# A change to a kernel

A Trainium2 kernel in raw Bass. Each change is traced through the code before it is run; then its result is given, and at the end why.

## The inputs

From the reference program:

~~~python
kernel_name = 'mk_macaron_d1_jaxref_r8_e05bc9'
~~~

The reference program's inputs, by name, type and shape:

~~~text
L0_attn_x: float32 [2, 1024, 128]
L0_attn_Wq: float32 [128, 1024]
L0_attn_Wk: float32 [128, 1024]
L0_attn_Wv: float32 [128, 1024]
L0_attn_W_pre_th: float32 [16, 16]
L0_attn_W_post_th: float32 [16, 16]
L0_attn_mem_k: float32 [16, 4, 64]
L0_attn_mem_v: float32 [16, 4, 64]
L0_attn_head_scale_params: float32 [1, 16, 1, 1]
L0_attn_Wg: float32 [128, 1024]
L0_attn_bg: float32 [1024]
L0_attn_Wo: float32 [1024, 128]
L0_ffn_w_gate: float32 [352, 128]
L0_ffn_w_up: float32 [352, 128]
L0_ffn_w_down: float32 [128, 352]
~~~

## The kernel

This version passes the check below. Parts that the changes do not touch are left out, as marked.

~~~python
from contextlib import ExitStack
import concourse.bass as bass
from concourse import mybir
ALU = mybir.AluOpType
ACT = mybir.ActivationFunctionType
F32 = mybir.dt.float32
BF16 = mybir.dt.bfloat16
U32 = mybir.dt.uint32
AX_X = mybir.AxisListType.X
P = 128
BANK = 512
NEG = -3.0e38
GONE = -3.39e38
LN_EPS = 1e-5
# ... lines 15 to 20 stand in the diff
    step = -(-width // (4 * n)) * 4
    return [(a, min(step, width - a)) for a in range(0, width, step)]
def chunks(width):
    return [(a, min(P, width - a)) for a in range(0, width, P)]
class Counter:
    def __init__(self, engine, sem):
        self.engine, self.sem, self.n = engine, sem, 0
    def link(self, instruction):
        self.n += 1
        instruction.then_inc(self.sem, 1)
        self.engine.wait_ge(self.sem, self.n)
def quantise_scale(link, v, src, amax, scale, rscale):
    link(v.tensor_reduce(amax, src, AX_X, ALU.max, apply_absolute_value=True))
    link(v.tensor_scalar(scale, amax, 1.0 / 6.0, 1e-12, ALU.mult, ALU.max))
    link(v.reciprocal(rscale, scale))
def quantise_levels(link, v, a, level, tmp):
    link(v.tensor_scalar(level, a, 5.0, 2.0, ALU.is_gt, ALU.mult))
    link(v.scalar_tensor_tensor(out=level, in0=a, scalar=3.5, in1=level, op0=ALU.is_gt, op1=ALU.add))
    link(v.scalar_tensor_tensor(out=level, in0=a, scalar=2.5, in1=level, op0=ALU.is_gt, op1=ALU.add))
    link(v.tensor_scalar(tmp, a, 1.75, None, ALU.is_gt))
    for mid in (1.25, 0.75, 0.25):
# ... lines 42 to 48 stand in the diff
    DH = HD // H
    MEM = mem_k.shape[0]
    I = w_gate.shape[0]
    NT = N // P
    PAIRS = H // 2
    J = N + MEM
    UNITS = N // 64
    G = 8
    KC = len(chunks(J))
    BLK_X = D // QBLOCK
    BLK_H = I // QBLOCK
    HB = 4
    ICH = chunks(I)
    assert D == P and 2 * DH == P and H * G == P
    all_sems = []
    with ExitStack() as ctx:
        def sb(stack, name, shape, dt=F32):
            return stack.enter_context(nc.sbuf_tensor(name, shape, dt))
        def ps(stack, name, shape, dt=F32):
            return stack.enter_context(nc.psum_tensor(name, shape, dt))
        def sem(name):
            s = nc.alloc_semaphore(name)
            all_sems.append(s)
# ... lines 72 to 77 stand in the diff
        mix_pre = sb(ctx, "mix_pre", [P, P])
        mix_post = sb(ctx, "mix_post", [P, P])
        row_sel = sb(ctx, "row_sel", [G, P], BF16)
        row_mask = sb(ctx, "row_mask", [G, G, 64], BF16)
        x_sb = sb(ctx, "x_sb", [P, NT, D])
        setup_weights(nc, ctx, sb, ps, sem, ident, mix_pre, mix_post, row_sel, row_mask, wpreT, wpostT,
                      w_gate, w_up, w_down, w_gu_dram, w_dn_dram, I, ICH, BLK_X, BLK_H, G, H)
        first_loop_sem = len(all_sems)
        def layer_norm(v, link, rows, stats, mv, std, rstd, xn, var_ready, std_ready):
            for t in rows:
                ins = v.bn_stats(stats[:, t, :], x_sb[:, t, :])
            link(ins)
            for t in rows:
                ins = v.bn_aggr(mv[:, t, :], stats[:, t, :])
            link(ins)
            v.tensor_scalar(std[:, :], mv[:, :, 1], LN_EPS, None, ALU.add).then_inc(var_ready, 1)
# ... lines 94 to 105 left out
                stats = sb(f, nm + "stats", [P, NT, 6])
                mv = sb(f, nm + "mv", [P, NT, 2])
# ... lines 108 to 118 left out
                scale = sb(f, nm + "scale", [P, HB * BLK_H])
# ... lines 120 to 266 left out
                        def turn(t):
                            if t >= 2:
                                pe.wait_ge(hqT_ready, t - 1)
                            else:
                                pe.wait_ge(xqT_ready, 2)
                            for c, (a0, m) in enumerate(ICH):
                                o = (t % HB) * I + a0
                                ins = te.transpose(tp[0:m, t % 2, c * P:(c + 1) * P], hq[:, o:o + m], ident[:, :])
                            ins.then_inc(hT_ready, 1)
# ... lines 276 to 288 left out
        def project(b, kT, v_sb):
            with ExitStack() as f:
# ... lines 291 to 429 left out
                def _(pe):
                    te = nc.tensor
                    pe.wait_ge(xn_ready, 1)
                    for t in range(NT):
                        ins = te.transpose(turned[:, t // 4, (t % 4) * P:(t % 4 + 1) * P], xn[:, t, :], ident[:, :])
                        if t % 4 == 3:
                            ins.then_inc(xnT_ready, 1)
# ... lines 437 to 447 left out
                    def turn(k):
                        kind, c, m = tiles[normed[k]]
                        pe.wait_ge(rows_ready, k + 1)
                        if k >= 2:
                            pe.wait_ge(turned_read, k - 1)
                        for p in range(PAIRS):
                            ins = te.transpose(turned[:, k % 2, p * P:p * P + m], rows_n[0:m, k % 2, p * P:(p + 1) * P],
                                               ident[0:m, 0:m])
                        ins.then_inc(turned_ready, 1)
                    for n, (kind, c, m) in enumerate(tiles):
                        if n >= 2:
                            slot_free(n - 2)
                        for s in range(2):
                            o = proj[0:m, n % 2, s * BANK:(s + 1) * BANK]
                            if kind == "g":
                                ins = te.matmul(o, w[3][:, c * P:(c + 1) * P], xT[:, MEM + s * BANK:MEM + (s + 1) * BANK],
                                                start=True, stop=True)
                                continue
                            a0 = c * P + (MEM if kind == "q" else 0)
                            mem = kind != "q" and c == 0
                            wt = w["vkq".index(kind)][:, s * BANK:(s + 1) * BANK]
                            ins = te.matmul(o, xT[:, a0:a0 + m], wt, start=True, stop=not mem)
                            if mem:
                                rows = (memv if kind == "v" else memk)[:, s * BANK:(s + 1) * BANK]
                                ins = te.matmul(o, ident[0:MEM, 0:P], rows, start=False, stop=True)
                        ins.then_inc(proj_ready, 1)
                        if n in order and order[n] >= 1:
                            turn(order[n] - 1)
                        if n == normed[-1]:
# ... lines 477 to 513 stand in the diff
                post_ready = sem("a_post_ready")
                at_ready = sem("a_at_ready")
                at_copied = sem("a_at_copied")
                at_done = sem("a_at_done")
                pv_ready = sem("a_pv_ready")
                gated = sem("a_gated")
                o_ready = sem("a_o_ready")
                added = sem("a_added")
# ... lines 522 to 680 stand in the diff
                    made, mixes, turned = [0], [0], [0]
                    def scores(u, p):
                        if p == 0:
                            pe.wait_ge(q_in, 32 * (u + 1))
                        for a0, n in pieces(width[u]):
                            if made[0] >= 2:
                                pe.wait_ge(qk_staged, made[0] - 1)
                            te.matmul(qk_ps[:, made[0] % 2, 0:n], q_diag[:, p, :], kT[:, p, a0:a0 + n],
                                      start=True, stop=True).then_inc(qk_ready, 1)
# ... lines 690 to 699 stand in the diff
                                pe.wait_ge(mix_copied, mixes[0] - 1)
                            lo = max(diag, a0)
                            masked = lo < a0 + n
                            o = mix_ps[:, mixes[0] % 2, :]
                            ins = te.matmul(o[:, 0:n], mix_pre[:, :], regrouped[:, t % SLOTS, a0:a0 + n],
                                            start=True, stop=not masked)
                            if masked:
                                ins = te.matmul(o[:, lo - a0:n], row_sel[:, :], row_mask[:, g, lo - diag:a0 + n - diag],
# ... lines 708 to 737 stand in the diff
                        if u >= 1:
# ... lines 739 to 763 stand in the diff
                kT = sb(kv, "kT", [P, PAIRS, J])
                v_sb = sb(kv, "v_sb", [P, KC, HD])
                project(b, kT, v_sb)
                attention(b, kT, v_sb)
            ffn(b, 1)
            nc.clear_and_free_semaphores(all_sems[first_loop_sem:])
            nc.all_engine_barrier()
def setup_weights(nc, ctx, sb, ps, sem, ident, mix_pre, mix_post, row_sel, row_mask, wpreT, wpostT,
                  w_gate, w_up, w_down, w_gu_dram, w_dn_dram, I, ICH, BLK_X, BLK_H, G, H):
    NCH = len(ICH)
    with ExitStack() as f:
        nat = sb(f, "s_nat", [P, 3 * NCH, P])
        amax = sb(f, "s_amax", [P, 3 * NCH * 8])
        scale = sb(f, "s_scale", [P, 3 * NCH * 8])
# ... lines 778 to 786 left out
        zeroed = sem("s_zeroed")
        pool_step = sem("s_pool_step")
# ... lines 789 to 795 left out
        turned = sem("s_turned")
        copied = sem("s_copied")
# ... lines 798 to 800 left out
        def _(sp):
            sp.wait_ge(zeroed, 3)
            for k, src in enumerate((w_gate, w_up)):
                for c, (a0, m) in enumerate(ICH):
                    sp.dma_start(nat[0:m, NCH * k + c, :], src[a0:a0 + m, :]).then_inc(loaded, 16)
            sp.dma_start(nat[:, 2 * NCH:3 * NCH, :].rearrange("p c k -> p (c k)")[:, 0:I], w_down).then_inc(loaded, 16)
            with nc.allow_non_contiguous_dma(reason="two 16 x 16 matrices, spread over the diagonals of 8 x 8 blocks"):
                for dst, src in ((mix_pre, wpreT), (mix_post, wpostT)):
                    for i in range(G):
                        sp.dma_start(dst[i:P:G, i:P:G], src).then_inc(mixes_in, 16)
# ... lines 811 to 817 left out
        def _(pool):
# ... lines 819 to 829 left out
            g.affine_select(out=row_mask[:, :, :], in_=row_mask[:, :, :], compare_op=ALU.is_ge, fill=NEG, base=0,
                            pattern=[[1, G], [-1, 64]], channel_multiplier=8).then_inc(consts, 1)
        @block.vector
        def _(dve):
            v = nc.vector
            steps = Counter(dve, dve_step)
            v.memset(nat[:, :, :], 0.0).then_inc(zeroed, 1)
            steps.link(v.memset(mix_pre[:, :], 0.0))
            v.memset(mix_post[:, :], 0.0).then_inc(zeroed, 1)
# ... lines 839 to 842 left out
            v.tensor_tensor(xs[:, :].rearrange("p (n e) -> p n e", e=QBLOCK), n3,
                            rscale[:, :].unsqueeze(2).to_broadcast([P, nb, QBLOCK]), ALU.mult).then_inc(scaled, 1)
# ... lines 845 to 849 left out
            v.tensor_tensor(wqz[:, :], level[:, :], sign[:, :], ALU.mult).then_inc(quantised, 1)
        @block.scalar
        def _(act):
# ... lines 853 to 855 left out
            a.activation(sign[:, :], xs[:, :], ACT.Sign).then_inc(mag_ready, 1)
            act.wait_ge(zeroed, 3)
            for k in range(2):
                act.wait_ge(turned, k + 1)
                a.activation(wT[:, k, 0:I], tp[:, k, 0:I], ACT.Copy).then_inc(copied, 1)
            act.wait_ge(turned, 3)
            a.activation(wT[:, 2, 0:(NCH - 1) * P], tp[:, 2, 0:(NCH - 1) * P], ACT.Copy)
            r = ICH[-1][1]
            a.activation(wT[0:r, 2, (NCH - 1) * P:], tp[0:r, 2, (NCH - 1) * P:NCH * P], ACT.Copy).then_inc(copied, 1)
        @block.tensor
        def _(pe):
            te = nc.tensor
            pe.wait_ge(quantised, 1)
            pe.wait_ge(consts, 3)
            for k in range(2):
                for c, (a0, m) in enumerate(ICH):
                    o = (NCH * k + c) * P
                    ins = te.transpose(tp[:, k, a0:a0 + m], wqz[0:m, o:o + P], ident[0:m, 0:m])
                ins.then_inc(turned, 1)
            for c, (a0, m) in enumerate(ICH):
# ... lines 876 to 881 stand in the diff
    from concourse import mybir as _mybir
    from concourse.bass_utils import run_bass_kernel_spmd as _run
    a = {k.replace("L0_attn_", "").replace("L0_ffn_", ""): _np.ascontiguousarray(v) for k, v in inputs.items()}
    heads, mem, dh = a["mem_k"].shape
    laid = {
        "x": a["x"], "wq": a["Wq"], "wk": a["Wk"], "wv": a["Wv"],
        "wpreT": _np.ascontiguousarray(a["W_pre_th"].T), "wpostT": _np.ascontiguousarray(a["W_post_th"].T),
        "mem_k": _np.ascontiguousarray(a["mem_k"].transpose(1, 0, 2).reshape(mem, heads * dh)),
        "mem_v": _np.ascontiguousarray(a["mem_v"].transpose(1, 0, 2).reshape(mem, heads * dh)),
# ... lines 891 to 896 stand in the diff
        arrays[f"in_{name}_dram"] = arr
        args.append(nc.dram_tensor(f"in_{name}_dram", arr.shape, _mybir.dt.from_np(arr.dtype), kind="ExternalInput").ap())
    args.append(nc.dram_tensor("out_0_dram", a["x"].shape, _mybir.dt.float32, kind="ExternalOutput").ap())
    macaron_kernel(nc, *args)
    r = _run(nc, [arrays], core_ids=[0])
    return r.results[0]["out_0_dram"]
~~~

## The check

Each version is built for the chip and then run in the instruction-level simulator with its race detector on. The run must end, and the outputs must be finite and agree with the reference within bounds. A version can fail by a data race, a semaphore race, a deadlock, NaN or inf, wrong values, a read of memory that it has not written, or a refusal by the build. The simulator fills memory that was never written with NaN and refuses most reads of bytes that still belong to an earlier tile. The race detector takes semaphore waits and drains, with what follows from them, as order. Queue order serves between TensorE's matmuls and transposes, except in the row-tile case below; on another engine it does not order a compute instruction's write after an earlier compute instruction's read, whatever the distance. It also counts as data races, when nothing orders them, two engines on one PSUM bank and 32-partition quadrant, reads included; two matmuls from different row tiles of one tiling mode into one bank and quadrant; and two Pool instructions in which different Q7 cores both read or both write the same 16 partitions, the cores being counted from each operand's start partition. A wait on an engine's compute instruction covers its earlier compute instructions. Most reads of SBUF or PSUM bytes last written under another tensor's name are refused, padding included.

## Change 1, to the kernel above

~~~diff
--- before.py
+++ after.py
@@ -15,6 +15,10 @@
 NORM_EPS = 1e-12
 TOPK = 64
 QK_SCALE = 10.0
+DIRECT_UNITS = 2
+AIM = 55
+DAMPING = 0.7
+SAMPLE = 256
 QBLOCK = 16
 def pieces(width):
     n = -(-width // BANK)
@@ -42,7 +46,7 @@
         link(v.scalar_tensor_tensor(out=tmp, in0=a, scalar=mid, in1=tmp, op0=ALU.is_gt, op1=ALU.add))
     link(v.scalar_tensor_tensor(out=level, in0=tmp, scalar=0.5, in1=level, op0=ALU.mult, op1=ALU.add))
 def macaron_kernel(nc, x, wq, wk, wv, wpreT, wpostT, mem_k, mem_v, head_scale, wg, bg, wo,
-                   w_gate, w_up, w_down, out):
+                   w_gate, w_up, w_down, z_table, step_table, out):
     B, N, D = x.shape
     H = wpreT.shape[0]
     HD = wq.shape[1]
@@ -72,6 +76,7 @@
             return s
         q_dram = nc.dram_tensor("q_scratch", (UNITS, P, PAIRS, 64), F32, kind="Internal").ap()
         gate_dram = nc.dram_tensor("gate_scratch", (P, PAIRS, N), F32, kind="Internal").ap()
+        s_dram = nc.dram_tensor("score_scratch", (2, PAIRS, P, N + MEM), F32, kind="Internal").ap()
         w_gu_dram = nc.dram_tensor("w_gu_scratch", (P, 2 * I), F32, kind="Internal").ap()
         w_dn_dram = nc.dram_tensor("w_dn_scratch", (P, len(ICH), P), F32, kind="Internal").ap()
         ident = sb(ctx, "ident", [P, P])
@@ -477,37 +482,69 @@
                             turn(len(normed) - 1)
         def attention(b, kT, v_sb):
             with ExitStack() as f:
+                SLOTS = 5
+                MIXED, PROBS, SMALL = 5, 3, 4
+                AT_SLOTS = KC + 4
                 q_diag = sb(f, "a_q_diag", [P, PAIRS, P])
                 gate_u = sb(f, "a_gate_u", [P, PAIRS, 64])
-                o_gated = sb(f, "a_o_gated", [P, PAIRS, 64])
                 w_o = sb(f, "a_w_o", [P, PAIRS, D])
                 stage = sb(f, "a_stage", [P, 2, J])
-                SLOTS = 12
                 regrouped = sb(f, "a_regrouped", [P, SLOTS, J])
-                mixed = sb(f, "a_mixed", [P, 3, J])
-                probs = sb(f, "a_probs", [P, 3, J])
-                attnT = sb(f, "a_attnT", [P, KC, H, 64])
-                top = sb(f, "a_top", [P, 2, TOPK])
-                negmax = sb(f, "a_negmax", [P, 2])
-                total = sb(f, "a_total", [P, 2])
-                rtotal = sb(f, "a_rtotal", [P, 2])
+                mixed = sb(f, "a_mixed", [P, MIXED, J])
+                probs = sb(f, "a_probs", [P, PROBS, J])
+                above = sb(f, "a_above", [P, 2, J], BF16)
+                unused = sb(f, "a_unused", [P, J], BF16)
+                attnT = sb(f, "a_attnT", [P, AT_SLOTS, H, 64])
+                top = sb(f, "a_top", [P, TOPK])
+                top16 = sb(f, "a_top16", [P, 16])
+                onehot = sb(f, "a_onehot", [P, 2, 16])
+                rank_iota = sb(f, "a_rank_iota", [P, 16])
+                ones = sb(f, "a_ones", [P, 1])
+                z_tab = sb(f, "a_z_tab", [P, UNITS * G])
+                step_tab = sb(f, "a_step_tab", [P, UNITS * G])
+                stats = sb(f, "a_stats", [P, SMALL, 6])
+                mv = sb(f, "a_mv", [P, SMALL, 2])
+                sigma = sb(f, "a_sigma", [P, SMALL])
+                negstep = sb(f, "a_negstep", [P, SMALL])
+                t0 = sb(f, "a_t0", [P, SMALL])
+                negt = sb(f, "a_negt", [P, 3, SMALL])
+                negt_short = sb(f, "a_negt_short", [P, SMALL], BF16)
+                base = sb(f, "a_base", [P, 2, SMALL])
+                signs = sb(f, "a_signs", [P, 3, SMALL])
+                rank = sb(f, "a_rank", [P, SMALL])
+                hit = sb(f, "a_hit", [P, SMALL])
+                kth = sb(f, "a_kth", [P, SMALL])
+                hits = sb(f, "a_hits", [1, SMALL], mybir.dt.int32)
+                negmax = sb(f, "a_negmax", [P, SMALL])
+                total = sb(f, "a_total", [P, SMALL])
+                rtotal = sb(f, "a_rtotal", [P, SMALL])
                 post = sb(f, "a_post", [P, 2, P])
                 qk_ps = ps(f, "a_qk_ps", [P, 2, BANK])
                 mix_ps = ps(f, "a_mix_ps", [P, 2, BANK])
                 at_ps = ps(f, "a_at_ps", [P, 2, BANK])
                 pv_ps = ps(f, "a_pv_ps", [P, PAIRS, 64])
                 o_ps = ps(f, "a_o_ps", [P, BANK])
-                wo_in = sem("a_wo_in")
+                hits_ps = o_ps[0:1, 2 * P:2 * P + 1]
+                consts_in = sem("a_consts_in")
                 zeroed = sem("a_zeroed")
                 q_in = sem("a_q_in")
                 gate_in = sem("a_gate_in")
                 dve_step = sem("a_dve_step")
+                pool_step = sem("a_pool_step")
                 qk_ready = sem("a_qk_ready")
                 qk_staged = sem("a_qk_staged")
-                moved = [[sem(f"a_moved{h}{s}") for s in range(2)] for h in range(3)]
+                written = [sem(f"a_written{k}") for k in range(2)]
+                gathered = [sem(f"a_gathered{k}") for k in range(SLOTS)]
                 mix_ready = sem("a_mix_ready")
                 mix_copied = sem("a_mix_copied")
-                top_ready = sem("a_top_ready")
+                max_ready = sem("a_max_ready")
+                spread_ready = sem("a_spread_ready")
+                threshold = [sem(f"a_threshold{k}") for k in range(3)]
+                counted = [sem(f"a_counted{k}") for k in range(3)]
+                rank_ready = sem("a_rank_ready")
+                kth_ready = sem("a_kth_ready")
+                hits_ready = sem("a_hits_ready")
+                hits_copied = sem("a_hits_copied")
                 exp_ready = sem("a_exp_ready")
                 probs_ready = sem("a_probs_ready")
                 rtotal_ready = sem("a_rtotal_ready")
@@ -522,159 +559,310 @@
                 width = [MEM + 64 * (u + 1) for u in range(UNITS)]
                 npiece = [len(pieces(wd)) for wd in width]
                 T = UNITS * G
+                FIRST = DIRECT_UNITS * G
                 def qk_count(u, p):
                     return sum(npiece[:u]) * PAIRS + npiece[u] * (p + 1)
                 def mix_count(t):
                     return sum(npiece[:t // G]) * G + npiece[t // G] * (t % G + 1)
+                slot0 = [sum(len(chunks(wd)) for wd in width[:u]) for u in range(UNITS)]
+                def at_slot(u, c):
+                    return (slot0[u] + c) % AT_SLOTS
                 def banks(u):
-                    full = [c for c in chunks(width[u]) if c[1] == P]
-                    rest = [c for c in chunks(width[u]) if c[1] < P]
-                    return [full[a:a + 4] for a in range(0, len(full), 4)] + [[c] for c in rest]
+                    out, cs = [], chunks(width[u])
+                    for c, (a0, m) in enumerate(cs):
+                        if out and len(out[-1]) < 4 and m == P and at_slot(u, c) == at_slot(u, c - 1) + 1:
+                            out[-1].append((c, a0, m))
+                        else:
+                            out.append([(c, a0, m)])
+                    return out
                 nbank = [len(banks(u)) for u in range(UNITS)]
                 def at_count(t):
                     return sum(nbank[:t // G]) * G + nbank[t // G] * (t % G + 1)
                 def next_pairs(t):
                     u, g = divmod(t, G)
-                    return (u + 1, range(2 * (g - 4), 2 * (g - 4) + 2)) if g >= 4 and u + 1 < UNITS else (u, ())
+                    return (u + 1, range(2 * g, 2 * g + 2)) if g < 4 and u + 1 < UNITS else (u, ())
+                END = T + 4
+                def value_pairs(s):
+                    u, g = divmod(s, G)
+                    if s >= T:
+                        return UNITS - 1, range(PAIRS) if s == END else ()
+                    return u - 1, range(2 * (g - 4), 2 * (g - 4) + 2) if g >= 4 and u >= 1 else ()
+                def after_values(s, lag):
+                    if s == END + lag:
+                        return UNITS - 1
+                    u = (s - lag) // G - 1
+                    return u if (s - lag) % G == G - 1 and 0 <= u < UNITS - 1 else None
+                STEPS = END + 4
                 block = f.enter_context(nc.Block())
                 @block.sync
                 def _(sp):
-                    sp.dma_start(w_o[:, :, :], wo.rearrange("(a p) n -> p a n", p=P)).then_inc(wo_in, 16)
+                    sp.dma_start(w_o[:, :, :], wo.rearrange("(a p) n -> p a n", p=P)).then_inc(consts_in, 16)
+                    sp.dma_start(z_tab[:, :], z_table).then_inc(consts_in, 16)
+                    sp.dma_start(step_tab[:, :], step_table).then_inc(consts_in, 16)
                     sp.wait_ge(zeroed, 1)
-                    def load_gate(u):
-                        if u >= 1:
-                            sp.wait_ge(gated, u)
-                        sp.dma_start(gate_u[:, :, :], gate_dram[:, :, 64 * u:64 * u + 64]).then_inc(gate_in, 16)
-                    for u in range(UNITS):
+                    def load_queries(u):
                         if u >= 1:
                             sp.wait_ge(qk_ready, qk_count(u - 1, PAIRS - 1))
                         for k in range(2):
                             sp.dma_start(q_diag[64 * k:64 * k + 64, :, 64 * k:64 * k + 64],
                                          q_dram[u, 64 * k:64 * k + 64]).then_inc(q_in, 16)
+                    def load_gates(u):
                         if u >= 1:
-                            load_gate(u - 1)
-                        for p in range(PAIRS):
-                            sp.wait_ge(qk_staged, qk_count(u, p))
-                            for g in range(G):
-                                t = G * u + g
-                                if p == 0 and g % 4 == 0 and t // 4 >= 3:
-                                    sp.wait_ge(mix_ready, mix_count(4 * (t // 4 - 3) + 3))
-                                sp.dma_start(regrouped[16 * p:16 * p + 16, t % SLOTS, 0:width[u]],
-                                             stage[g:P:G, p % 2, 0:width[u]]).then_inc(
-                                                 moved[t // 4 % 3][p % 2], 16)
-                    load_gate(UNITS - 1)
+                            sp.wait_ge(o_ready, u)
+                        sp.dma_start(gate_u[:, :, :], gate_dram[:, :, 64 * u:64 * u + 64]).then_inc(gate_in, 16)
+                    def write_scores(u, p):
+                        sp.wait_ge(qk_staged, qk_count(u, p))
+                        sp.dma_start(s_dram[u % 2, p, :, 0:width[u]], stage[:, p % 2, 0:width[u]]).then_inc(
+                            written[p % 2], 16)
+                    def read_group(t):
+                        u, g = divmod(t, G)
+                        if g == 0:
+                            for k in range(2):
+                                sp.wait_ge(written[k], 64 * (u + 1))
+                        if t >= SLOTS:
+                            sp.wait_ge(mix_ready, mix_count(t - SLOTS))
+                        rows = s_dram[u % 2].rearrange("a (k g) j -> (a k) g j", g=G)
+                        sp.dma_start(regrouped[:, t % SLOTS, 0:width[u]], rows[:, g, 0:width[u]]).then_inc(
+                            gathered[t % SLOTS], 16)
+                    load_queries(0)
+                    load_gates(0)
+                    for p in range(PAIRS):
+                        write_scores(0, p)
+                    load_queries(1)
+                    for t in range(SLOTS - 1):
+                        read_group(t)
+                    for s in range(STEPS):
+                        u, todo = next_pairs(s) if s < T else (0, ())
+                        if len(todo):
+                            if todo[0] == 0 and u >= 2:
+                                sp.wait_ge(mix_ready, mix_count(G * (u - 1) - 1))
+                            for p in todo:
+                                write_scores(u, p)
+                        if s % G == 4 and s // G + 2 < UNITS:
+                            load_queries(s // G + 2)
+                        if s + SLOTS - 1 < T:
+                            read_group(s + SLOTS - 1)
+                        u = after_values(s, 2)
+                        if u is not None and u + 1 < UNITS:
+                            load_gates(u + 1)
                 @block.gpsimd
                 def _(pool):
-                    nc.gpsimd.memset(q_diag[:, :, :], 0.0).then_inc(zeroed, 1)
-                    for t in range(T):
-                        pool.wait_ge(rtotal_ready, t + 1)
-                        if t >= 2:
-                            pool.wait_ge(at_done, t - 1)
-                        nc.gpsimd.tensor_scalar(post[:, t % 2, :], mix_post[:, :], rtotal[:, t % 2:t % 2 + 1], None,
-                                                ALU.mult).then_inc(post_ready, 1)
+                    g = nc.gpsimd
+                    steps = Counter(pool, pool_step)
+                    steps.link(g.memset(q_diag[:, :, :], 0.0))
+                    g.memset(ones[:, :], 1.0)
+                    for r in range(16):
+                        ins = g.memset(rank_iota[:, r:r + 1], float(r))
+                    ins.then_inc(zeroed, 1)
+                    pool.wait_ge(consts_in, 48)
+                    def cell(x, t):
+                        return x[:, t % SMALL:t % SMALL + 1]
+                    def first_threshold(t):
+                        pool.wait_ge(spread_ready, t - FIRST + 1)
+                        steps.link(g.tensor_tensor(cell(negstep, t), cell(sigma, t), step_tab[:, t:t + 1], ALU.mult))
+                        steps.link(g.tensor_scalar(cell(t0, t), cell(sigma, t), z_tab[:, t:t + 1],
+                                                   mv[:, t % SMALL, 0:1], ALU.mult, ALU.add))
+                        g.tensor_scalar(cell(negt[:, 0], t), cell(t0, t), -1.0, None, ALU.mult).then_inc(threshold[0], 1)
+                        pool.wait_ge(threshold[0], t - FIRST + 1)
+                        steps.link(g.tensor_scalar(cell(base[:, 0], t), cell(negstep, t), float(width[t // G] - 2 * AIM),
+                                                   cell(negt[:, 0], t), ALU.mult, ALU.add))
+                    def second_threshold(t):
+                        pool.wait_ge(counted[0], t - FIRST + 1)
+                        g.tensor_scalar(cell(negt[:, 1], t), cell(signs[:, 0], t), cell(negstep, t),
+                                        cell(base[:, 0], t), ALU.mult, ALU.add).then_inc(threshold[1], 1)
+                        pool.wait_ge(threshold[1], t - FIRST + 1)
+                        steps.link(g.tensor_scalar(cell(base[:, 1], t), cell(negstep, t), float(width[t // G] - 2 * AIM),
+                                                   cell(negt[:, 1], t), ALU.mult, ALU.add))
+                    def third_threshold(t):
+                        pool.wait_ge(counted[1], t - FIRST + 1)
+                        steps.link(g.tensor_scalar(cell(negt_short, t), cell(signs[:, 1], t), cell(negstep, t),
+                                                   cell(base[:, 1], t), ALU.mult, ALU.add))
+                        g.tensor_copy(cell(negt[:, 2], t), cell(negt_short, t)).then_inc(threshold[2], 1)
+                    def rank_below(t):
+                        pool.wait_ge(counted[2], t - FIRST + 1)
+                        g.tensor_scalar(cell(rank, t), cell(signs[:, 2], t), -0.5, TOPK - 1 - 0.5 * width[t // G],
+                                        ALU.mult, ALU.add).then_inc(rank_ready, 1)
+                    for s in range(T + 3):
+                        if FIRST <= s - 1 < T:
+                            third_threshold(s - 1)
+                        if FIRST <= s < T:
+                            first_threshold(s)
+                        if FIRST <= s - 1 < T:
+                            rank_below(s - 1)
+                        if FIRST <= s < T:
+                            second_threshold(s)
+                        t = s - 3
+                        if t >= 0:
+                            pool.wait_ge(rtotal_ready, t + 1)
+                            if t >= 2:
+                                pool.wait_ge(at_done, t - 1)
+                            g.tensor_scalar(post[:, t % 2, :], mix_post[:, :], cell(rtotal, t), None,
+                                            ALU.mult).then_inc(post_ready, 1)
                 @block.vector
                 def _(dve):
                     v = nc.vector
                     steps = Counter(dve, dve_step)
-                    def top64(t):
+                    def cell(x, t):
+                        return x[:, t % SMALL:t % SMALL + 1]
+                    def spread(t):
+                        u = t // G
+                        wd = width[u]
+                        dve.wait_ge(mix_copied, mix_count(t))
+                        x = mixed[:, t % MIXED, :]
+                        v.tensor_reduce(cell(negmax, t), x[:, 0:wd], AX_X, ALU.max, negate=True).then_inc(max_ready, 1)
+                        if t < FIRST:
+                            return
+                        seen = wd - 64 - MEM
+                        by = -(-seen // SAMPLE)
+                        steps.link(v.bn_stats(stats[:, t % SMALL, :], x[:, MEM:MEM + seen:by]))
+                        steps.link(v.bn_aggr(mv[:, t % SMALL, :], stats[:, t % SMALL, :]))
+                        bits = cell(sigma, t).bitcast(U32)
+                        steps.link(v.tensor_scalar(bits, mv[:, t % SMALL, 1:2].bitcast(U32), 1, None,
+                                                   ALU.logical_shift_right))
+                        v.tensor_scalar(bits, bits, float(0x1FBD1DF5), None, ALU.add).then_inc(spread_ready, 1)
+                    def eight_at_a_time(t, src, scratch, ordered):
+                        for r in range(TOPK // 8):
+                            eight = top[:, 8 * r:8 * r + 8]
+                            ordered(v.max(eight, src))
+                            if r < TOPK // 8 - 1:
+                                ordered(v.match_replace(out=scratch, in_to_replace=eight, in_values=src, imm_value=GONE))
+                            src = scratch
+                        return v.tensor_copy(cell(kth, t), top[:, TOPK - 1:TOPK])
+                    def find_kth(t):
                         wd = width[t // G]
-                        dve.wait_ge(mix_copied, mix_count(t))
-                        if t >= 3:
-                            dve.wait_ge(at_done, t - 2)
-                        src = mixed[:, t % 3, 0:wd]
-                        scratch = probs[:, t % 3, 0:wd]
-                        for r in range(TOPK // 8):
-                            eight = top[:, t % 2, 8 * r:8 * r + 8]
-                            steps.link(v.max(eight, src))
-                            if r < TOPK // 8 - 1:
-                                steps.link(v.match_replace(out=scratch, in_to_replace=eight, in_values=src,
-                                                           imm_value=GONE))
-                            src = scratch
-                        v.tensor_scalar(negmax[:, t % 2:t % 2 + 1], top[:, t % 2, 0:1], -1.0, None,
-                                        ALU.mult).then_inc(top_ready, 1)
+                        src, scratch = mixed[:, t % MIXED, 0:wd], probs[:, t % PROBS, 0:wd]
+                        if t >= PROBS:
+                            dve.wait_ge(at_done, t - PROBS + 1)
+                        if t < FIRST:
+                            eight_at_a_time(t, src, scratch, steps.link).then_inc(kth_ready, 1)
+                            return
+                        dve.wait_ge(counted[2], t - FIRST + 1)
+                        steps.link(v.scalar_tensor_tensor(out=scratch, in0=above[:, t % 2, 0:wd], scalar=NEG, in1=src,
+                                                          op0=ALU.mult, op1=ALU.min))
+                        steps.link(v.max(top16[:, 0:8], scratch))
+                        steps.link(v.match_replace(out=scratch, in_to_replace=top16[:, 0:8], in_values=scratch,
+                                                   imm_value=GONE))
+                        steps.link(v.max(top16[:, 8:16], scratch))
+                        dve.wait_ge(rank_ready, t - FIRST + 1)
+                        steps.link(v.tensor_scalar(onehot[:, 0, :], rank_iota[:, :], cell(rank, t), 0.0, ALU.is_equal,
+                                                   ALU.add, accum_out=cell(hit, t)))
+                        v.scalar_tensor_tensor(out=onehot[:, 1, :], in0=onehot[:, 0, :], scalar=1.0, in1=top16[:, :],
+                                               op0=ALU.mult, op1=ALU.mult, accum_out=cell(kth, t)).then_inc(kth_ready, 1)
                     def mask(t):
                         wd = width[t // G]
+                        dve.wait_ge(kth_ready, t + 1)
+                        if t >= FIRST:
+                            dve.wait_ge(hits_copied, t - FIRST + 1)
+                            rows_found = v.value_load(hits[0:1, t % SMALL:t % SMALL + 1], min_val=0, max_val=P)
+                            with v.If(rows_found != P):
+                                eight_at_a_time(t, mixed[:, t % MIXED, 0:wd], probs[:, (t + 1) % PROBS, 0:wd],
+                                                lambda ins: v.drain())
+                                v.drain()
                         dve.wait_ge(exp_ready, t + 1)
-                        v.scalar_tensor_tensor(out=probs[:, t % 3, 0:wd], in0=mixed[:, t % 3, 0:wd],
-                                               scalar=top[:, t % 2, TOPK - 1:TOPK], in1=probs[:, t % 3, 0:wd],
-                                               op0=ALU.is_ge, op1=ALU.mult,
-                                               accum_out=total[:, t % 2:t % 2 + 1]).then_inc(probs_ready, 1)
+                        v.scalar_tensor_tensor(out=probs[:, t % PROBS, 0:wd], in0=mixed[:, t % MIXED, 0:wd],
+                                               scalar=cell(kth, t), in1=probs[:, t % PROBS, 0:wd],
+                                               op0=ALU.is_ge, op1=ALU.mult, accum_out=cell(total, t)).then_inc(probs_ready, 1)
                         dve.wait_ge(probs_ready, t + 1)
-                        v.reciprocal(rtotal[:, t % 2:t % 2 + 1], total[:, t % 2:t % 2 + 1]).then_inc(rtotal_ready, 1)
+                        v.reciprocal(cell(rtotal, t), cell(total, t)).then_inc(rtotal_ready, 1)
                     def gate(u):
-                        dve.wait_ge(pv_ready, u + 1)
+                        dve.wait_ge(pv_ready, PAIRS * (u + 1))
                         dve.wait_ge(gate_in, 16 * (u + 1))
-                        v.tensor_tensor(o_gated[:, :, :], pv_ps[:, :, :], gate_u[:, :, :], ALU.mult).then_inc(gated, 1)
+                        v.tensor_tensor(gate_u[:, :, :], pv_ps[:, :, :], gate_u[:, :, :], ALU.mult).then_inc(gated, 1)
                     def add(u):
                         dve.wait_ge(o_ready, u + 1)
                         o = 64 * (u % 2)
                         rows = x_sb[o:o + 64, u // 2, :]
                         v.tensor_tensor(rows, o_ps[o:o + 64, 0:D], rows, ALU.add).then_inc(added, 1)
-                    for t in range(T + 5):
-                        if t < T:
-                            top64(t)
-                        if 1 <= t <= T:
-                            mask(t - 1)
-                        if t >= G and t % G == 2:
-                            gate(t // G - 1)
-                        if t >= G and t % G == 4:
-                            add(t // G - 1)
+                    dve.wait_ge(zeroed, 1)
+                    for s in range(STEPS):
+                        if s < T:
+                            spread(s)
+                        if 0 <= s - 2 < T:
+                            find_kth(s - 2)
+                        if 0 <= s - 3 < T:
+                            mask(s - 3)
+                        if after_values(s, 1) is not None:
+                            gate(after_values(s, 1))
+                        if after_values(s, 3) is not None:
+                            add(after_values(s, 3))
                 @block.scalar
                 def _(act):
                     a = nc.scalar
                     staged, copied, turned = [0], [0], [0]
+                    def cell(x, t):
+                        return x[:, t % SMALL:t % SMALL + 1]
                     def stage_pair(u, p):
-                        if p >= 2:
-                            for h in (2 * u, 2 * u + 1):
-                                act.wait_ge(moved[h % 3][p % 2], 64 * (4 * (h // 3) + p // 2))
-                        elif u >= 1:
-                            for h in (2 * u - 2, 2 * u - 1):
-                                act.wait_ge(moved[h % 3][p % 2], 64 * 4 * (h // 3 + 1))
+                        if p >= 2 or u >= 1:
+                            act.wait_ge(written[p % 2], 16 * (4 * u + p // 2))
                         for a0, n in pieces(width[u]):
                             act.wait_ge(qk_ready, staged[0] + 1)
                             a.activation(stage[:, p % 2, a0:a0 + n], qk_ps[:, staged[0] % 2, 0:n],
                                          ACT.Copy).then_inc(qk_staged, 1)
                             staged[0] += 1
                     def copy_mixed(t):
-                        if t >= 3:
-                            act.wait_ge(probs_ready, t - 2)
+                        if t >= MIXED:
+                            act.wait_ge(probs_ready, t - MIXED + 1)
                         for a0, n in pieces(width[t // G]):
                             act.wait_ge(mix_ready, copied[0] + 1)
-                            a.activation(mixed[:, t % 3, a0:a0 + n], mix_ps[:, copied[0] % 2, 0:n],
+                            a.activation(mixed[:, t % MIXED, a0:a0 + n], mix_ps[:, copied[0] % 2, 0:n],
                                          ACT.Copy).then_inc(mix_copied, 1)
                             copied[0] += 1
+                    def count(t, k):
+                        wd = width[t // G]
+                        act.wait_ge(threshold[k], t - FIRST + 1)
+                        if k == 2 and t >= 2:
+                            act.wait_ge(kth_ready, t - 1)
+                        out = above[:, t % 2, 0:wd] if k == 2 else unused[:, 0:wd]
+                        a.activation(out, mixed[:, t % MIXED, 0:wd], ACT.Sign, bias=cell(negt[:, k], t),
+                                     scale=1.0 + 2.0 ** -23 if k == 2 else 1.0,
+                                     accum_out=cell(signs[:, k], t)).then_inc(counted[k], 1)
                     def exponentials(t):
                         wd = width[t // G]
-                        act.wait_ge(top_ready, t + 1)
-                        a.activation(probs[:, t % 3, 0:wd], mixed[:, t % 3, 0:wd], ACT.Exp,
-                                     bias=negmax[:, t % 2:t % 2 + 1]).then_inc(exp_ready, 1)
+                        act.wait_ge(max_ready, t + 1)
+                        act.wait_ge(kth_ready, t + 1)
+                        if t >= 1:
+                            act.wait_ge(probs_ready, t)
+                        a.activation(probs[:, t % PROBS, 0:wd], mixed[:, t % MIXED, 0:wd], ACT.Exp,
+                                     bias=cell(negmax, t)).then_inc(exp_ready, 1)
+                    def copy_hits(t):
+                        act.wait_ge(hits_ready, t - FIRST + 1)
+                        a.activation(hits[0:1, t % SMALL:t % SMALL + 1], hits_ps, ACT.Copy).then_inc(hits_copied, 1)
                     def copy_attnT(t):
                         u, g = divmod(t, G)
                         if g == 0 and u >= 1:
-                            act.wait_ge(pv_ready, u)
+                            last = u - 1 if len(chunks(width[u])) + len(chunks(width[u - 1])) > AT_SLOTS else u - 2
+                            if last >= 0:
+                                act.wait_ge(pv_ready, PAIRS * (last + 1))
                         for bank in banks(u):
                             act.wait_ge(at_ready, turned[0] + 1)
-                            m, c0, k = bank[0][1], bank[0][0] // P, len(bank)
-                            for j in range(k):
-                                ins = a.activation(
-                                    attnT[0:m, c0 + j, :, g:64:G],
-                                    at_ps[0:m, turned[0] % 2, j * P:(j + 1) * P].rearrange("p (h i) -> p h i", h=H),
-                                    ACT.Copy)
-                            ins.then_inc(at_copied, 1)
+                            c, _, m = bank[0]
+                            k = len(bank)
+                            sl = at_slot(u, c)
+                            a.activation(attnT[0:m, sl:sl + k, :, g:64:G],
+                                         at_ps[0:m, turned[0] % 2, 0:k * P].rearrange("p (c h i) -> p c h i", c=k, h=H),
+                                         ACT.Copy).then_inc(at_copied, 1)
                             turned[0] += 1
                     for p in range(PAIRS):
                         stage_pair(0, p)
-                    for t in range(T + 2):
-                        if t < T:
-                            copy_mixed(t)
-                        if 1 <= t <= T:
-                            exponentials(t - 1)
-                        if t >= 2:
-                            copy_attnT(t - 2)
-                        if t < T:
-                            u, todo = next_pairs(t)
+                    for s in range(STEPS):
+                        if s < T:
+                            copy_mixed(s)
+                        if FIRST <= s - 1 < T:
+                            count(s - 1, 1)
+                        if 0 <= s - 4 < T:
+                            copy_attnT(s - 4)
+                        if FIRST <= s - 1 < T:
+                            count(s - 1, 2)
+                        if FIRST <= s - 3 < T:
+                            copy_hits(s - 3)
+                        if 0 <= s - 3 < T:
+                            exponentials(s - 3)
+                        if s < T:
+                            u, todo = next_pairs(s)
                             for p in todo:
                                 stage_pair(u, p)
+                        if FIRST <= s < T:
+                            count(s, 0)
                 @block.tensor
                 def _(pe):
                     te = nc.tensor
@@ -690,10 +878,7 @@
                             made[0] += 1
                     def mix(t):
                         u, g = divmod(t, G)
-                        if g % 4 == 0:
-                            h = t // 4
-                            for s in range(2):
-                                pe.wait_ge(moved[h % 3][s], 256 * (h // 3 + 1))
+                        pe.wait_ge(gathered[t % SLOTS], 16 * (t // SLOTS + 1))
                         diag = width[u] - 64
                         for a0, n in pieces(width[u]):
                             if mixes[0] >= 2:
@@ -708,30 +893,37 @@
                                                 start=False, stop=True)
                             ins.then_inc(mix_ready, 1)
                             mixes[0] += 1
+                    def sum_hits(t):
+                        pe.wait_ge(kth_ready, t + 1)
+                        if t > FIRST:
+                            pe.wait_ge(hits_copied, t - FIRST)
+                        te.matmul(hits_ps, hit[:, t % SMALL:t % SMALL + 1], ones[:, :], start=True,
+                                  stop=True).then_inc(hits_ready, 1)
                     def turn(t):
                         pe.wait_ge(probs_ready, t + 1)
                         pe.wait_ge(post_ready, t + 1)
                         for bank in banks(t // G):
                             if turned[0] >= 2:
                                 pe.wait_ge(at_copied, turned[0] - 1)
-                            for j, (a0, m) in enumerate(bank):
+                            for j, (c, a0, m) in enumerate(bank):
                                 ins = te.matmul(at_ps[0:m, turned[0] % 2, j * P:(j + 1) * P],
-                                                probs[:, t % 3, a0:a0 + m], post[:, t % 2, :], start=True, stop=True)
+                                                probs[:, t % PROBS, a0:a0 + m], post[:, t % 2, :], start=True, stop=True)
                             ins.then_inc(at_ready, 1)
                             turned[0] += 1
+                    def turn_done():
                         pe.wait_ge(at_ready, turned[0])
                         pe.sem_inc(at_done, 1)
-                    def values(u):
-                        pe.wait_ge(at_copied, at_count(G * u + G - 1))
-                        if u >= 1:
-                            pe.wait_ge(gated, u)
+                    def values(u, p):
+                        if p == 0:
+                            pe.wait_ge(at_copied, at_count(G * u + G - 1))
+                            if u >= 1:
+                                pe.wait_ge(gated, u)
                         cs = chunks(width[u])
-                        for p in range(PAIRS):
-                            for k in range(2):
-                                h = 2 * p + k
-                                for c, (a0, m) in enumerate(cs):
-                                    ins = te.matmul(pv_ps[64 * k:64 * k + 64, p, :], v_sb[0:m, c, h * DH:(h + 1) * DH],
-                                                    attnT[0:m, c, h, :], start=(c == 0), stop=(c == len(cs) - 1))
+                        for k in range(2):
+                            h = 2 * p + k
+                            for c, (a0, m) in enumerate(cs):
+                                ins = te.matmul(pv_ps[64 * k:64 * k + 64, p, :], v_sb[0:m, c, h * DH:(h + 1) * DH],
+                                                attnT[0:m, at_slot(u, c), h, :], start=(c == 0), stop=(c == len(cs) - 1))
                         ins.then_inc(pv_ready, 1)
                     def project_out(u):
                         pe.wait_ge(gated, u + 1)
@@ -739,25 +931,32 @@
                             pe.wait_ge(added, u)
                         o = 64 * (u % 2)
                         for p in range(PAIRS):
-                            ins = te.matmul(o_ps[o:o + 64, 0:D], o_gated[:, p, :], w_o[:, p, :],
+                            ins = te.matmul(o_ps[o:o + 64, 0:D], gate_u[:, p, :], w_o[:, p, :],
                                             start=(p == 0), stop=(p == PAIRS - 1))
                         ins.then_inc(o_ready, 1)
-                    pe.wait_ge(wo_in, 16)
+                    pe.wait_ge(consts_in, 48)
+                    pe.wait_ge(zeroed, 1)
                     for p in range(PAIRS):
                         scores(0, p)
-                    for t in range(T + 5):
-                        if t < T:
-                            mix(t)
-                        if 2 <= t < T + 2:
-                            turn(t - 2)
-                        if t < T:
-                            u, todo = next_pairs(t)
+                    mix(0)
+                    for s in range(STEPS):
+                        if 0 <= s - 4 < T:
+                            turn(s - 4)
+                        if FIRST <= s - 3 < T:
+                            sum_hits(s - 3)
+                        if 0 <= s - 4 < T:
+                            turn_done()
+                        if s + 1 < T:
+                            mix(s + 1)
+                        if s < T:
+                            u, todo = next_pairs(s)
                             for p in todo:
                                 scores(u, p)
-                        if t >= G and t % G == 1:
-                            values(t // G - 1)
-                        if t >= G and t % G == 3:
-                            project_out(t // G - 1)
+                        u, todo = value_pairs(s)
+                        for p in todo:
+                            values(u, p)
+                        if after_values(s, 2) is not None:
+                            project_out(after_values(s, 2))
         with nc.Fori(0, B) as b:
             ffn(b, 0)
             with ExitStack() as kv:
@@ -876,6 +1075,20 @@
                 o = 2 * NCH * P + a0
                 ins = te.transpose(tp[0:m, 2, c * P:(c + 1) * P], wqz[:, o:o + m], ident[:, :])
             ins.then_inc(turned, 1)
+def threshold_tables(rows, mem, heads):
+    import numpy as np
+    from statistics import NormalDist
+    normal = NormalDist()
+    groups = P // heads
+    z = np.zeros((P, rows // groups), np.float32)
+    step = np.zeros((P, rows // groups), np.float32)
+    for t in range(DIRECT_UNITS * groups, rows // groups):
+        for i in range(groups):
+            n = mem + 64 * (t // groups) + groups * i + t % groups + 1
+            q = normal.inv_cdf(1.0 - AIM / n)
+            z[i::groups, t] = q
+            step[i::groups, t] = -0.5 * DAMPING / (n * normal.pdf(q))
+    return z, step
 def kernel(**inputs):
     import numpy as _np
     import concourse.bacc as _bacc
@@ -891,6 +1104,7 @@
         "head_scale": a["head_scale_params"].reshape(heads), "wg": a["Wg"], "bg": a["bg"], "wo": a["Wo"],
         "w_gate": a["w_gate"], "w_up": a["w_up"], "w_down": a["w_down"],
     }
+    laid["z_table"], laid["step_table"] = threshold_tables(a["x"].shape[1], mem, heads)
     nc = _bacc.Bacc("TRN2", target_bir_lowering=False, num_devices=1)
     arrays, args = {}, []
     for name, arr in laid.items():
~~~

### Trace

1. Hunks in order.
   - Constants: DIRECT_UNITS=2, AIM, DAMPING, SAMPLE. New inputs z_table and step_table. DRAM scratch s_dram (2,PAIRS,P,N+MEM).
   - Buffers: SLOTS 12→5, mixed 3→5, probs 3, attnT KC+4 ring slots. Per-group cells have SMALL=4. o_gated is removed and gate_u is now gated in place.
   - PSUM: `hits_ps = o_ps[0:1, 2 * P:2 * P + 1]`, inside the o_ps bank.
   - Semaphores: moved is replaced by written and gathered. threshold, counted, rank_ready, kth_ready, hits_ready and hits_copied are new.
   - Sync: scores go to DRAM and come back per group. Pool: threshold arithmetic. Vector: spread, find_kth, mask with a `v.If`, gate and add at new steps. Scalar: count, copy_hits, ring attnT. Tensor: sum_hits, turn_done, per-pair values. Host: tables.

2. Space. With J = N+MEM, the J-wide fp32 rows go from 20 (2+12+3+3) to 15 (2+5+5+3), plus three BF16 rows worth 1.5. attnT gains 4·16·64·4 = 16384 bytes, and o_gated gives back 8·64·4 = 2048. With J a little over 1024, the 3.5 saved rows are about 14 KiB, so growth is small. The full total cannot be formed. PSUM is 2+2+2+1+1 = 8 banks, as before.

3. Scores through DRAM. Does a write of unit u to `s_dram[u % 2]` overtake reads of unit u-2? For u>=2 and p=0 there is `sp.wait_ge(mix_ready, mix_count(G * (u - 1) - 1))`, which is the mix of the last group of unit u-2, and that mix waited on its gather. Reads wait for `written[k]` at 64(u+1), which is 4 writes of 16 per parity per unit. At u=0 that is 64. Slot reuse: read_group(5) waits for mix_count(0). All of this is ordered.

4. Stage reuse: `written[p % 2]` at 16*(4u + p//2). For u=0, p=2 this is 16, the write of p=0. For u=1, p=0 it is 64, all four even pairs. No two writes on one of these semaphores overlap, since each later write follows a stage copy that waited for the earlier one.

5. Deadlock walk at a middle step s=20.
   - ACT copy_mixed(20) needs PE mix(20), issued in PE step 19.
   - count(19,1) needs threshold[1] from Pool iteration 19. copy_attnT(16) needs PE turn(16) in step 20, which needs probs_ready 17 (DVE step 19) and post_ready 17 (Pool iteration 19).
   - count(19,2) needs Pool iteration 20's first item, which needs only counted[1]. copy_hits(17) needs sum_hits(17) in PE step 20, needing kth_ready 18 from DVE step 19.
   - DVE find_kth(18) needs at_done 16, from PE step 19. mask(17) needs hits_copied 2, from ACT step 20.
   
   Every edge points backwards. No cycle appears.

6. Scratch inside the `v.If`: probs[(t+1)%3]. At DVE step t+3, find_kth(t+1) has already waited for at_done t-1, so turn(t-2), the last reader of that slot, is finished. exponentials(t+1) waits for probs_ready t+1, after mask(t). Each instruction there is followed by `v.drain()`. The slot is safe.

7. gate_u: the gate writes in place; project_out reads it after `gated`; load_gates(u) overwrites it after o_ready u. pv_ps is rewritten only after gated u. ones and rank_iota come before zeroed, and PE and DVE both wait for that. hit is rewritten four groups later, after mask waited for hits_copied. These close.

8. The o_ps bank now has two uses. project_out writes o_ps[o:o+64, 0:D] and DVE add reads the same rows. sum_hits writes and ACT copy_hits reads partition 0, column 256. For even u, o=0, so quadrants 0 and 1 are used, and the hits cell lies in quadrant 0 of the same 2 KiB bank. The Trainium skill states for PSUM that different addresses in one bank and quadrant still collide, and that guarding must go by bank and quadrant. Are the uses ordered?

9. First trip, u=0. project_out(0) runs at s=17: (17-2)%8=7, 15//8-1=0. add(0) runs at DVE step 18, since 15%8=7. DVE step 18 issues spread(18), find_kth(16), mask(15), then add(0).
   - sum_hits(16), the first, is in PE step 19. It waits `kth_ready` >= 17, which find_kth(16) increments before add(0) is issued. hits_copied is not waited for at t=FIRST.
   - Before it, turn(15) waits probs_ready 16 (mask(15), also before add(0)), post_ready 16 (Pool, from rtotal of group 15) and at_copied (ACT's copy of an earlier group).
   - The step-18 waits of mix(19) and scores(3,…) are on gathered, mix_copied and qk_staged, none of which comes after add(0).
   - `added` is waited for only in project_out, next at s=25.
   
   So a PE write of o_ps quadrant 0 and a DVE read of o_ps[0:64] have no order between them. add(0) waits only for o_ready 1, so it does not follow sum_hits(16) either.

10. Reader against reader: ACT copy_hits(16) waits only for hits_ready 1, so it may also meet add(0) on that bank and quadrant. Reads count.

11. Second place, u=2, s=33. PE issues sum_hits(30), mix(34), scores(5,2..3), project_out(2). project_out waits gated 3, from DVE step 32, where mask(29) waited only for hits_copied 14 (group 29). mix(34) is one piece and waits for the copy of mix(32). scores(5,3) waits for pair 1, staged in ACT step 32. ACT copy_hits(30) belongs to ACT step 33. So a PE write of o_ps[0:64] is unordered against ACT's read of hits_ps. Odd u uses quadrants 2 and 3 and is clear.

12. Operands: hits_ps is fp32 from a K=128 matmul; ACT writes int32 in SBUF; Pool touches only SBUF. Sign biases are [P,1] cells. No refusal shows in the printed lines; the acceptance of `value_load` and `v.If` rests on the builder.

13. Weighing: no build refusal or cycle was found, and value errors would come later than the race. The missing order between add(0) and sum_hits(16) holds on every schedule, since no semaphore chain connects them, and step 11 repeats the fault between ACT and PE. The forecast is a data race on the o_ps bank, quadrant 0, reported first around group 16.

Verdict before the run: it fails with a data race (chance of passing: 6 in 100).

### Result

The version failed with a data race.

~~~text
PsumBankConflict: PSUM bank conflict (core 0): PE WRITE(a_o_ps) and the earlier DVE READ(a_o_ps) both use PSUM bank 7, partitions 0-31, and nothing orders them: the earlier instruction is DVE instruction #538 and engine PE is only synchronized with DVE instructions through #537.
Prior Instruction I-5265 : DVE TensorTensor wait:S[a_o_ready]>=1 out=[dt.float32@x_sb_set:[[1024, 64], [1, 128]]] in=[dt.float32@a_o_ps_set:[[512, 64], [1, 128]], dt.float32@x_sb_set:[[1024, 64], [1, 128]]] op=AluOpType.add  update:S[a_added]++1
Current Instruction I-17155 :  PE Matmult wait:S[a_kth_ready]>=17 out=[dt.float32@a_o_ps_set+256:[[512, 1], [1, 1]]] in=[dt.float32@a_ones_set:[[1, 128], [1, 1]], dt.float32@a_hit_set:[[4, 128], [1, 1]]] start_tensor_calc=True stop_tensor_calc=True tile_size=(128, 32) tile_position=(0, 0)  update:S[a_hits_ready]++1
~~~

## Trying a fix

Steps 9 to 11 found this fault: `I-17155`, the first `sum_hits` (`kth_ready` at 17), meets `add(0)`, DVE #538, on bank 7, partitions 0-31. The repair must order hits and projections both ways; `add` must precede `mask`, which otherwise waits on `sum_hits` in a cycle.

~~~diff
--- before.py
+++ after.py
@@ -780,10 +780,10 @@
                         if 0 <= s - 2 < T:
                             find_kth(s - 2)
+                        if after_values(s, 3) is not None:
+                            add(after_values(s, 3))
                         if 0 <= s - 3 < T:
                             mask(s - 3)
                         if after_values(s, 1) is not None:
                             gate(after_values(s, 1))
-                        if after_values(s, 3) is not None:
-                            add(after_values(s, 3))
                 @block.scalar
                 def _(act):
@@ -896,4 +896,5 @@
                     def sum_hits(t):
                         pe.wait_ge(kth_ready, t + 1)
+                        pe.wait_ge(added, (t + 1) // G - 1)
                         if t > FIRST:
                             pe.wait_ge(hits_copied, t - FIRST)
@@ -928,4 +929,6 @@
                     def project_out(u):
                         pe.wait_ge(gated, u + 1)
+                        if u >= 1:
+                            pe.wait_ge(hits_copied, min(T, G * (u + 2) - 1) - FIRST)
                         if u >= 1:
                             pe.wait_ge(added, u)
~~~

Each `sum_hits` now follows the adds of all projections issued before it, and each projection follows all earlier hit copies, so `add` and `copy_hits` are ordered too. The risk is a cycle: `sum_hits(8u+15)` needs `add(u)`, which stands before `mask(8u+15)` and needs only PE step 8u+17. The counts fit, 1 at group 16, 2 at group 23, and 7 copies at u=1. A hidden value error or race remains possible, but a pass is likelier. Chance of passing: 77 in 100.

The patched version deadlocked.

~~~text
DeadlockException: Deadlock detected!
simulate(): machine quiescent with 12 timeline(s) still parked — deadlock:
  Core 0: ACT waits for PE, PE waits for ACT.
  The program has branches, so an instruction said to be still to come may never run.
  Core 0: ACT is stuck at I-16017 (EventSemaphore, just before kernel.py:841): a_pv_ready (Sem192) is 88 and must be >= 96. PE I-17039 (Matmult, kernel.py:926) adds 1 on each pass of its loop, and PE is stuck in that loop at I-19840; 127 more instructions would add to it.
  Core 0: PE is stuck at I-19840 (Matmult, kernel.py:910): a_at_copied (Sem190) is 224 and must be >= 225. ACT I-13650 (Activation, kernel.py:841) adds 1 on each pass of its loop, and ACT is stuck in that loop at I-16017; 335 more instructions would add to it.
[cut]
~~~

### A second try, on top of the first

The bank 7 fault no longer shows; a cycle it hid does. ACT needs `a_pv_ready` at 96 = 8·12, so `last` is 11: `copy_attnT(96)`, the first group of unit 12, waits for all of `values(11, p)`. Likely J lies a little over 1024, so units 11 and 12 take 7 chunks each, 14 against `AT_SLOTS` 13. But `value_pairs` issues `values(11, p)` in PE steps 100 to 103, after `turn(96)`, whose third bank waits for `a_at_copied` 225. The change set this off: it moved `values(u - 1)` behind `turn(8u)`, and its ring of `KC + 4` slots does not hold both units here. Where neighbouring units overlap, all pairs must be issued at g = 3, after the previous unit's last `turn` and before the next unit's first. Widening the ring would cost space that step 2 cannot vouch for. Later overlapping units repeat the fault.

~~~diff
--- before.py
+++ after.py
@@ -587,4 +587,6 @@
                     if s >= T:
                         return UNITS - 1, range(PAIRS) if s == END else ()
+                    if u >= 1 and len(chunks(width[u])) + len(chunks(width[u - 1])) > AT_SLOTS:
+                        return u - 1, range(PAIRS) if g == 3 else ()
                     return u - 1, range(2 * (g - 4), 2 * (g - 4) + 2) if g >= 4 and u >= 1 else ()
                 def after_values(s, lag):
~~~

PE step 99 now issues all eight pairs of `values(11, p)`. They wait for `copy_attnT(95)` in ACT step 99, whose turn is already issued, and for `gated` 11 from DVE step 96, so `copy_attnT(96)` gets its 96. Units 13 to 15 follow the same pattern, and `gate` still comes later. Order and count of the `pv_ready` increments, and the space, stay the same. The main risk is a race or value error in the units not yet reached. Chance of passing: 80 in 100.

The patched version passed the check.

The run confirms that the cycle and the bank race are gone. The check passed; no chip run was made. No run tested a hunk alone. It is a cure, but `added` and `hits_copied` are waited for also around the projections of odd `u`, whose rows lie in quadrants 2 and 3, and pairs of crowded units lose their spread. The first try's "needs only PE step 8u+17" holds of PE alone: `add(u)` also stands behind `spread(8u+18)` and `find_kth(8u+16)`, which wait for ACT too, but for no later PE step. That J slightly exceeds 1024 was a marked guess.

## Why change 1 failed

The Trainium skill's PSUM page decides the race: accesses by two engines need order per bank and quadrant, whatever the columns. Before the change, `o_ps` held only projections, paired by `o_ready` and `added`.

The deadlock's rule: on one in-order engine, a reader that frees a slot must be issued before work that waits on its refill. Before, `values(u - 1)` came one step before `turn(8u)`.

A chip risks `PSUM_COLLISION` and spoiled reads where the accesses overlap; not run here.

The trace in hindsight. The forecast before the first run was right: steps 8 and 9 decided it.

Step 5 is false in "Every edge points backwards" and "No cycle appears": it walked only s=20. The run after the first try met the cycle at `u` = 12, group 96. Step 13's "no build refusal or cycle was found" rests on that walk and does not show that there was none.

Step 6's reason fails for the last group, which has no `find_kth(t+1)`. Its conclusion holds there, because `mask` waits for the `hits_copied` of its own group, and PE issues `turn(t-2)` before that `sum_hits`.

Step 11's second race recounts correctly: there the patched version waits for `hits_copied` 15. Step 10's pair is unordered in the failing version, as the step says; the patched version orders it through `added`. The first result confirms only step 9's pair. The wait for 96 instead of 88 shows only that the chunks of units 11 and 12 together exceed `AT_SLOTS`.

To carry over. When a small result is parked in spare columns of a PSUM bank, check every engine's access to that bank and quadrant in both directions, unless waits already order them. Walk the wait cycles also where a ring first runs short of slots, not only at a middle step.
